# A change to a kernel

A Trainium2 kernel in Tile for eight cores. Each change is traced through the code before it is run; then its result is given, and at the end why.

## The inputs

From the reference program:

~~~python
kernel_name = 'mk_early_fusion_d1_tok_img2048_r4_1f2298'
~~~

The reference program's inputs, by name, type and shape, before any split over the cores:

~~~text
x: bfloat16 [8, 256, 64, 2]
txt: bfloat16 [8, 128, 512]
L0_tok_log_dt: bfloat16 [256]
L0_tok_log_w_real: bfloat16 [256, 64]
L0_tok_w_imag: bfloat16 [256, 64]
L0_attn_W_to_kv: bfloat16 [128, 512]
L0_attn_W_compress: bfloat16 [64, 128]
L0_attn_ln_gamma: bfloat16 [64]
L0_attn_ln_beta: bfloat16 [64]
L0_attn_W_q_comp: bfloat16 [64, 64]
L0_attn_W_kv_comp: bfloat16 [128, 64]
L0_attn_W_comp2lat: bfloat16 [128, 64]
L0_attn_W_out_res: bfloat16 [512, 128]
L0_attn_b_out_res: bfloat16 [512]
L0_ffn_gate_weight: bfloat16 [8, 512]
L0_ffn_gate_w: bfloat16 [8, 352, 512]
L0_ffn_up_w: bfloat16 [8, 352, 512]
L0_ffn_down_w: bfloat16 [8, 512, 352]
L0_ffn_sh_gate_w: bfloat16 [704, 512]
L0_ffn_sh_up_w: bfloat16 [704, 512]
L0_ffn_sh_down_w: bfloat16 [512, 704]
~~~

## The kernel

This version passes the check below. Parts that the changes do not touch are left out, as marked.

~~~python
import math
import ml_dtypes
import numpy as np
from concourse import mybir
BF = mybir.dt.bfloat16
F32 = mybir.dt.float32
AF = mybir.ActivationFunctionType
ALU = mybir.AluOpType
AX = mybir.AxisListType
GROUPS = [list(range(8))]
ALL = ("core_a", "core_b", "hbm")
T = 384
TOK = 256
HS = 32
D = 512
F = 352
FS = 704
NE = 8
MAGIC = 12582912.0
def input_shard_spec():
    return {
        "x": (None, ALL, None, None),
# ... lines 23 to 33 left out
def _bf(a):
    return np.ascontiguousarray(np.asarray(a, np.float32)).astype(ml_dtypes.bfloat16)
# ... lines 36 to 77 left out
CB = {}
# ... lines 79 to 82 left out
CBW = _o
def kernel(tc, ins, outs):
# ... lines 85 to 87 left out
    C = {k: nc.inline_tensor(v, name="cst_" + k) for k, v in _consts().items()}
    LNEXP = "natural_log_exp_and_others"
    with tc.sbuf_pool(name="sb", bufs=1) as sb, tc.psum_pool(name="ps", bufs=8) as pp:
        sa_cm = tc.tile_pool(name="sa", bufs=1)
        sa = sa_cm.__enter__()
        def st(shape, dt, name):
            return sb.tile(shape, dt, name=name)
        def sx(shape, dt, name, tag=None):
            return sa.tile(shape, dt, name=name, tag=tag or name)
        def ps(name, dt=F32, cols=None):
            cols = cols or (512 if dt == F32 else 1024)
            return pp.tile([128, cols], dt, name=name, tag="ps")
# ... lines 100 to 107 left out
        A = sx([98, 128], BF, "A")
# ... lines 109 to 137 left out
        K_ = {n: cbt[:, a:b] for n, (a, b) in CB.items()}
# ... lines 139 to 147 left out
        wc2 = sx([128, 64], BF, "wc2")
# ... lines 149 to 151 left out
        wo = st([65, 512], BF, "wo")
# ... lines 153 to 155 left out
        with tc.manual_schedule(engines={mybir.EngineType.PE, mybir.EngineType.Activation, mybir.EngineType.DVE, mybir.EngineType.Pool}):
# ... lines 157 to 160 left out
            dtp = sx([32, 1], F32, "dtp")
            dve.tensor_scalar(out=dtp[:], in0=dt_[:], scalar1=1.0 / (2 * math.pi), scalar2=None, op0=ALU.mult)
            def dup(ap, n=32):
                return ap.unsqueeze(2).to_broadcast([n, 64, 2])
            def dd(ap):
                return ap.rearrange("p (n r) -> p n r", r=2)
            S_ = sx([64, 128], BF, "S_")
            sg = sx([32, 64], F32, "sg")
            sh_ = sx([32, 64], BF, "sh_")
            dve.tensor_scalar(out=sg[:], in0=wr[:], scalar1=dt_[:, 0:1], scalar2=None, op0=ALU.mult)
            dve.tensor_copy(out=sh_[:], in_=sg[:])
            act.copy(out=dd(S_[0:32, :]), in_=dup(sh_[:]))
            dve.tensor_tensor(out=dd(S_[32:64, :]), in0=dup(sg[:]), in1=dup(sh_[:]), op=ALU.subtract)
            ph = sx([32, 64], F32, "ph")
            hi = sx([32, 64], BF, "hi")
            r1 = sx([32, 64], F32, "r1")
            mid = sx([32, 64], BF, "mid")
            dve.tensor_scalar(out=ph[:], in0=wim[:], scalar1=dtp[:, 0:1], scalar2=None, op0=ALU.mult)
            dve.tensor_copy(out=hi[:], in_=ph[:])
            act.copy(out=dd(A[0:32, :]), in_=dup(hi[:]))
            dve.tensor_tensor(out=r1[:], in0=ph[:], in1=hi[:], op=ALU.subtract)
            dve.tensor_copy(out=mid[:], in_=r1[:])
            act.copy(out=dd(A[32:64, :]), in_=dup(mid[:]))
            dve.tensor_tensor(out=dd(A[64:96, :]), in0=dup(r1[:]), in1=dup(mid[:]), op=ALU.subtract)
            sga, sgk = ps("sga"), ps("sgk")
            pe.matmul(sga[:, 0:512], lhsT=S_[:], rhs=kx[0:64, 0, 0:512], start=True, stop=True)
            pe.matmul(sgk[:, 0:288], lhsT=S_[:], rhs=kx[0:64, 0, 512:800], start=True, stop=True)
            xa = [ps("xa0"), ps("xa1")]
            xk = [ps("xk0"), ps("xk1")]
            for j in range(2):
                pe.matmul(xa[j][:, 0:512], lhsT=A[:], rhs=kx[:, j, 0:512], start=True, stop=True)
            for j in range(2):
                pe.matmul(xk[j][:, 0:288], lhsT=A[:], rhs=kx[:, j, 512:800], start=True, stop=True)
            mg = sx([128, 24, HS], BF, "mg")
            mgo = sx([128, HS], F32, "mgo")
# ... lines 196 to 202 left out
            dve.tensor_tensor(out=w2[:, 1], in0=wim[0:32], in1=wim[0:32], op=ALU.mult)
            dve.tensor_tensor(out=w2[:, 0], in0=w2[:, 0], in1=w2[:, 1], op=ALU.add)
            dve.reciprocal(out=w2[:, 1], in_=w2[:, 0])
            Rr = sx([128, 2, 800], F32, "Rr", "rg")
            t2 = sx([128, 2, 800], F32, "t2")
            act.activation(out=Rr[:, 1, 0:512], in_=xa[1][:, 0:512], func=AF.Copy, bias=MAGIC)
            act.activation(out=Rr[:, 1, 512:800], in_=xk[1][:, 0:288], func=AF.Copy, bias=MAGIC)
            act.preload_act_table(AF.Sin)
            for (x, a, b) in ((xa, 0, 512), (xk, 512, 800)):
                dve.tensor_scalar(out=Rr[:, 0, a:b], in0=x[0][:, 0:b - a], scalar1=MAGIC, scalar2=None, op0=ALU.add)
                for j in range(2):
                    dve.scalar_tensor_tensor(out=t2[:, j, a:b], in0=Rr[:, j, a:b], scalar=MAGIC, in1=x[j][:, 0:b - a],
                                             op0=ALU.subtract, op1=ALU.subtract)
            SGU = st([128, 8, 768], BF, "SGU")
            pool.memset(SGU[:, :, FS:768], 0.0)
            SGUv = SGU[:, :, 0:FS].rearrange("p k (r f) -> p k r f", r=NE)
            GT = st([128, 4, NE, F], BF, "GT")
            UT = st([128, 4, NE, F], BF, "UT")
            DT = st([128, 8, 28, 64], BF, "DT")
            o512 = st([128, 128], BF, "o512")
            pool.memset(o512[:], 1.0 / 512)
            sq64 = st([128, 64], BF, "sq64")
            pool.memset(sq64[0:64, :], 1.0 / 64)
            pool.memset(sq64[64:128, :], -1.0 / 64)
            mneg = st([128, 128], BF, "mneg")
            pool.memset(mneg[64:128, :], -1.0 / 64)
            SE = math.sqrt(1e-5)
            scv = st([128, 1], F32, "scv")
            pool.memset(scv[0:64, :], 1.0)
            pool.memset(scv[64:128, :], SE)
            e10 = st([128, 2], F32, "e10")
            pool.memset(e10[:, 0:1], 1e-10)
            pool.memset(e10[:, 1:2], 1e-5)
            vv = st([128, 3, 128], BF, "vv")
            oT = st([65, T], BF, "oT")
            ch = st([65, T], BF, "ch")
            wccA = st([128, 4, 128], BF, "wccA")
            pool.memset(wccA[:, :, 64:128], 1.0 / 512)
            dt_o = st([128, 28, 64], BF, "dt_o")
            pool.memset(dt_o[64:128, 27, :], 0.0)
            rw = sx([32, 64], F32, "rw")
            pool.tensor_scalar(out=rw[:], in0=w2[:, 1], scalar1=-1.0, scalar2=None, op0=ALU.mult)
            pool.tensor_tensor(out=nat[:, 0], in0=dup(wr[0:32]), in1=dup(rw[:]), op=ALU.mult)
            pool.tensor_tensor(out=nat[:, 1], in0=dup(wim[0:32]), in1=dup(rw[:]), op=ALU.mult)
            xd = sx([128, 2, 2, 64, 2], BF, "xd")
            for t in range(2):
                for r in range(2):
                    pool.tensor_scalar(out=xd[:, t, r], in0=xs[:, t, :, r].unsqueeze(2).to_broadcast([128, 64, 2]),
                                       scalar1=2.0, scalar2=None, op0=ALU.mult)
            s_ = sx([128, 2, 24, HS], BF, "s_", "stu")
            so = sx([128, 2, HS], F32, "so")
            sf = s_[:].rearrange("p j l h -> p j (l h)")
            SC = -2 * math.pi
# ... lines 256 to 260 left out
            wps = ps("wps", BF)
            for j, src in enumerate((sg_n, su_n)):
                for k in range(4):
                    o = 88 * (4 * j + k)
                    pe.transpose(wps[:, o:o + 88], src[:, 128 * k:128 * k + 128], ident[0:88, 0:88])
            gt_o = sx([128, 4, F], BF, "gt_o")
            ut_o = sx([128, 4, F], BF, "ut_o")
            wpg = []
            for src in (wg_n, wu_n):
                for kk in range(2):
                    wp = ps("wp", BF)
                    wpg.append(wp)
                    for k2 in range(2):
                        k = 2 * kk + k2
                        for a, n in ((0, 128), (1, 128), (2, 96)):
                            pe.transpose(wp[:, F * k2 + 128 * a:F * k2 + 128 * a + n],
                                         src[0:n, a, 128 * k:128 * k + 128], ident[0:n, 0:n])
            def gu_out(dst, q):
                act.copy(out=dst[:, 2 * (q % 2):2 * (q % 2) + 2, :], in_=wpg[q][:, 0:2 * F].rearrange("p (k f) -> p k f", k=2))
            dnf = dn_n[:].rearrange("p e f -> p (e f)")
            def dt_mm(j0, j1):
                wp = ps("wpd", BF)
                for j in range(j0, j1):
                    n = 64 if j == 27 else 128
                    s__ = dnf[:, 128 * j:128 * j + 128] if j < 22 else sd_n[:, 128 * (j - 22):128 * (j - 22) + n]
                    pe.transpose(wp[0:n, 64 * (j - j0):64 * (j - j0) + 64], s__, ident[0:64, 0:64])
                return wp
            def dt_out(wp, base, j0, j1):
                je = min(j1, 27)
                act.copy(out=dt_o[:, j0:je, :].rearrange("p a b -> p (a b)"), in_=wp[:, 64 * (j0 - base):64 * (je - base)])
                if j1 == 28:
                    act.copy(out=dt_o[0:64, 27, :], in_=wp[0:64, 64 * (27 - base):64 * (28 - base)])
            wpd1 = dt_mm(14, 28)
            cps = ps("cps", BF)
            for t in range(2):
                for r in range(2):
                    pe.transpose(cps[:, 256 * r + 128 * t:256 * r + 128 * t + 128], xd[:, t, r].rearrange("p n d -> p (n d)"), ident[:])
            cb = sx([128, 2, 8, HS], BF, "cb")
            act.copy(out=cb[:].rearrange("p a b c -> p (a b c)"), in_=cps[:, 0:512])
            act.copy(out=sgu_o[:].rearrange("p a b -> p (a b)"), in_=wps[:, 0:704])
            gu_out(gt_o, 0)
            gu_out(gt_o, 1)
            tg = sx([128, 2, 24, HS], BF, "tg")
            dve.tensor_tensor(out=tg[:, :, 0:16], in0=s_[:, :, 0:16], in1=mg[:, 0:16].unsqueeze(1).to_broadcast([128, 2, 16, HS]), op=ALU.mult)
# ... lines 305 to 308 left out
            kvm = sx([128, 1], F32, "kvm")
            act.activation(out=kvj[:], in_=wkv[:], func=AF.Copy, scale=-1.0 / D, accum_out=kvm[:])
            kvb = sx([128, 1], BF, "kvb")
            act.copy(out=kvb[:], in_=kvm[:])
            wtp = ps("wtp")
            pe.matmul(wtp[:, 0:64], lhsT=wcp[:], rhs=K_["cm"][0:64], start=True, stop=True)
            wcpT = sx([128, 64], BF, "wcpT")
            act.copy(out=wcpT[:], in_=wtp[:, 0:64])
            hx = st([128, 4, 128], BF, "hx")
            txp = ps("txp", BF)
            for k in range(4):
                pe.transpose(txp[:, 128 * k:128 * k + 128], txn[:, 128 * k:128 * k + 128], ident[:])
            wsp = ps("wsp")
            for k in range(4):
                o = slice(128 * k, 128 * k + 128)
                pe.matmul(wsp[:, o], lhsT=ident[:], rhs=wkv[:, o], start=True, stop=False)
                pe.matmul(wsp[:, o], lhsT=wor[:, k, :], rhs=ident[:], start=False, stop=True)
            gu_out(ut_o, 2)
            act.copy(out=hx[:].rearrange("p k t -> p (k t)"), in_=txp[:, 0:512])
            wccp = ps("wccp")
            for k in range(4):
                pe.matmul(wccp[:, 64 * k:64 * k + 64], lhsT=wkv[:, 128 * k:128 * k + 128], rhs=wcpT[:], start=True, stop=False)
                pe.matmul(wccp[:, 64 * k:64 * k + 64], lhsT=kvb[:].to_broadcast([128, 128]), rhs=wcpT[:], start=False, stop=True)
            gu_out(ut_o, 3)
            act.copy(out=wccA[:, :, 0:64], in_=wccp[:, 0:256].rearrange("p (a b) -> p a b", a=4))
            dt_out(wpd1, 14, 14, 28)
            hsq2 = st([128, 512], BF, "hsq2")
            act.activation(out=hsq2[:], in_=hx[:].rearrange("p k t -> p (k t)"), func=AF.Square, scale=SE)
            wsum = sx([128, 512], BF, "wsum")
            wsr = sx([128, 1], F32, "wsr")
            wsb = sx([128, 1], BF, "wsb")
            one = sx([128, 2, HS], F32, "one")
            dve.tensor_tensor(out=one[:], in0=so[:], in1=mgo[:].unsqueeze(1).to_broadcast([128, 2, HS]), op=ALU.mult)
            dve.tensor_scalar(out=one[:, 0], in0=one[:, 0], scalar1=-1.0, scalar2=None, op0=ALU.add)
            e2a = sx([128, 8, 8, HS], BF, "e2a")
            e2b = sx([128, 8, 8, HS], BF, "e2b", "eg")
            def outer(e, dst, j, a0, a1):
                n = a1 - a0
                e.tensor_tensor(out=dst[:, a0:a1], in0=tg[:, j, a0:a1].unsqueeze(2).to_broadcast([128, n, 8, HS]),
                                in1=tg[:, j, 8:16].unsqueeze(1).to_broadcast([128, n, 8, HS]), op=ALU.mult)
            PA, PE2 = 2, 3
            outer(pool, e2a, 0, 0, PE2)
            outer(pool, e2b, 1, 0, PE2)
            with tc.collective(replica_groups=GROUPS, shared_outs=[SGUv, GT[:, 0:2]], sems=2, stream="w0") as cc:
                for i, (o_, i_) in enumerate(((SGUv, sgu_o[:]), (GT[:, 0:2], gt_o[:, 0:2]))):
                    inc = cc.remote_dma_broadcast_einops(o_, i_, remote_sem=cc.sems[i], repeat="R p k f -> S p k R f")
                    cc.wait_inc(cc.sems[i], inc, acquire=[o_])
            outer(dve, e2a, 0, PE2, 8)
            outer(dve, e2b, 1, PE2, 8)
            pool.tensor_tensor(out=e2a[:, 0:PE2], in0=e2a[:, 0:PE2], in1=e2b[:, 0:PE2], op=ALU.add)
            dve.tensor_tensor(out=tg[:, :, 16:24], in0=s_[:, :, 16:24], in1=mg[:, 16:24].unsqueeze(1).to_broadcast([128, 2, 8, HS]), op=ALU.mult)
            iw = sx([128, 2, HS], F32, "iw")
# ... lines 361 to 365 left out
            dve.tensor_tensor(out=qq[:, 0], in0=tm[:, 0, 0], in1=tm[:, 1, 1], op=ALU.subtract)
            dve.tensor_tensor(out=qq[:, 1], in0=tm[:, 0, 1], in1=tm[:, 1, 0], op=ALU.add)
            dve.tensor_tensor(out=e2a[:, PE2:8], in0=e2a[:, PE2:8], in1=e2b[:, PE2:8], op=ALU.add)
            tu = sx([128, 2, 2, 8, HS], BF, "tu", "stu")
            for y in range(2):
# ... lines 371 to 373 left out
            dve.tensor_tensor(out=uv[:, 0], in0=tu[:, 0, 0], in1=tu[:, 1, 1], op=ALU.subtract)
            dve.tensor_tensor(out=uv[:, 1], in0=tu[:, 0, 1], in1=tu[:, 1, 0], op=ALU.add)
            g1 = sx([128, 8, 8, HS], BF, "g1", "rg")
            g2 = sx([128, 8, 8, HS], BF, "g2", "eg")
            def gprod(e, dst, j, k0, k1, h0, h1):
                n = k1 - k0
                sh = [128, n, 8, h1 - h0]
                e.tensor_tensor(out=dst[:, k0:k1, :, h0:h1], in0=cb[:, j, :, h0:h1].unsqueeze(1).to_broadcast(sh),
                                in1=uv[:, j, k0:k1, h0:h1].unsqueeze(2).to_broadcast(sh), op=ALU.mult)
            snd = sx([128, 8, 4, HS], BF, "snd")
            e2f = e2a[:].rearrange("p a b h -> p (a b) h")
            g1v = g1[:].rearrange("p (k s) c h -> p s k c h", s=2)
            def g_half(hh):
                h0, h1 = 16 * hh, 16 * hh + 16
                gprod(pool, g2, 1, 0, PA, h0, h1)
                gprod(dve, g1, 0, 0, 8, h0, h1)
                gprod(dve, g2, 1, PA, 8, h0, h1)
                pool.tensor_tensor(out=g1[:, 0:PA, :, h0:h1], in0=g1[:, 0:PA, :, h0:h1], in1=g2[:, 0:PA, :, h0:h1], op=ALU.subtract)
                dve.tensor_tensor(out=g1[:, PA:8, :, h0:h1], in0=g1[:, PA:8, :, h0:h1], in1=g2[:, PA:8, :, h0:h1], op=ALU.subtract)
            def kp_half(hh):
                h0 = 16 * hh
                kp = ps("kp%d" % hh)
                for h in range(16):
                    for s in range(2):
                        pe.matmul(kp[64 * s:64 * s + 64, 32 * h:32 * h + 32], lhsT=e2f[:, :, h0 + h],
                                  rhs=g1v[:, s, :, :, h0 + h], start=True, stop=True)
                kps.append(kp)
            kps = []
            def snd_half(hh):
                src = kps[hh][:].rearrange("p (h k c) -> p c k h", h=16, k=4)
                if hh == 0:
                    dve.tensor_copy(out=snd[:, :, :, 0:16], in_=src)
                else:
                    dve.tensor_copy(out=snd[:, 0:4, :, 16:32], in_=src[:, 0:4])
                    act.copy(out=snd[:, 4:8, :, 16:32], in_=src[:, 4:8])
            qk = st([128, 3, T], BF, "qk")
            mt = st([128, T], BF, "mt")
            def hpart(k, lo, n):
                if lo >= TOK:
                    return hx[:, k, lo - TOK:lo - TOK + n]
                return rcv[:, lo // HS:(lo + n) // HS, k, :]
            def norm_qkv(lo):
                n = 128
                sl_ = slice(lo, lo + n)
# ... lines 418 to 421 left out
                if lo >= TOK:
                    hv = [hsq2[:, 128 * k:128 * k + 128] for k in range(4)]
                else:
                    hsq = st([128, 512], BF, "hsq%d" % i)
                    hq = hsq[:].rearrange("p (r k h) -> p r k h", r=4, k=4)
# ... lines 427 to 433 left out
                if lo >= TOK:
                    act.copy(out=mt[64:128, sl_], in_=ccp[64:128, 0:n])
                yield
                vp = ps("vp")
                for k in range(4):
                    pe.matmul(vp[0:64, 0:n], lhsT=o512[:, 0:64], rhs=hv[k], start=(k == 0), stop=False)
                pe.matmul(vp[0:64, 0:n], lhsT=sq64[:], rhs=sq[:], start=False, stop=True)
                yield
                lnv = st([64, n], F32, "lnv%d" % i)
# ... lines 443 to 445 left out
                if lo < TOK:
                    act.copy(out=mt[64:128, sl_], in_=ccp[64:128, 0:n])
                yield
                dve.tensor_tensor(out=ch[0:64, sl_], in0=ccp[0:64, 0:n], in1=srs[:], op=ALU.mult)
                yield
                qp = ps("qp")
                for j in range(3):
                    pe.matmul(qp[:, n * j:n * j + n], lhsT=wqkv[:, 128 * j:128 * j + 128], rhs=ch[:, sl_], start=True, stop=True)
                pe.matmul(qp[:, 384:448], lhsT=ch[:, sl_], rhs=wqkv[:, 384:448], start=True, stop=True)
                dve.tensor_tensor(out=qk[:, 0:3, sl_], in0=qp[:, 0:384].rearrange("p (j t) -> p j t", j=3),
                                  in1=K_["cs3"].rearrange("p (j t) -> p j t", j=3)[:, :, sl_], op=ALU.mult)
                yield
                act.copy(out=vv[:, i, 0:64], in_=qp[:, 384:448])
                yield
            def adv(g, n):
                for _ in range(n):
                    next(g)
            tx = norm_qkv(TOK)
            n0 = norm_qkv(0)
            n1 = norm_qkv(128)
            next(tx)
            g_half(0)
            kp_half(0)
            next(tx)
            g_half(1)
            pool.memset(ch[64:65, :], 1.0)
            pool.memset(oT[64:65, :], 1.0)
            pool.memset(vv[:, :, 64:128], 1.0)
            wom = sx([65, 1], F32, "wom")
            woc = st([65, 512], BF, "woc")
            dve.tensor_reduce(out=wom[64:65], in_=wo[64:65, :], axis=AX.X, op=ALU.add)
            dve.tensor_scalar(out=wom[64:65], in0=wom[64:65], scalar1=-1.0 / D, scalar2=None, op0=ALU.mult)
            dve.tensor_scalar(out=woc[64:65, :], in0=wo[64:65, :], scalar1=wom[64:65, 0:1], scalar2=None, op0=ALU.add)
            snd_half(0)
            act.activation(out=wsum[:], in_=wsp[:], func=AF.Copy, accum_out=wsr[:])
            act.copy(out=wsb[:], in_=wsr[:])
            act.preload_act_table_set(LNEXP)
            wqg = sx([64, 65], BF, "wqg")
            wkg = sx([128, 65], BF, "wkg")
            wj = sx([128, 2, 64], F32, "wj")
            wjs = sx([128, 2], F32, "wjs")
            for j, (n, w, g) in enumerate(((64, wq, wqg), (128, wkvc, wkg))):
                dve.tensor_tensor(out=g[:, 0:64], in0=w[:], in1=gb[0:n, 0], op=ALU.mult)
                dve.tensor_tensor(out=wj[0:n, j], in0=w[:], in1=gb[0:n, 1], op=ALU.mult)
            for j, (n, g) in enumerate(((64, wqg), (128, wkg))):
                dve.tensor_reduce(out=wjs[0:n, j:j + 1], in_=wj[0:n, j], axis=AX.X, op=ALU.add)
            for j, (n, g) in enumerate(((64, wqg), (128, wkg))):
                dve.tensor_copy(out=g[:, 64:65], in_=wjs[0:n, j:j + 1])
            kp_half(1)
            snd_half(1)
            next(tx)
            next(tx)
            rcv = st([128, 8, 4, HS], BF, "rcv")
            with tc.collective(replica_groups=GROUPS, shared_outs=[rcv[:]], sems=1, stream="tok") as cc:
                inc = cc.remote_dma_broadcast_einops(
                    rcv[:].rearrange("p r k h -> p r (k h)"), snd[:].rearrange("p c k h -> p c (k h)"),
                    remote_sem=cc.sems[0], rearrange="R p S f -> S p R f")
                cc.wait_inc(cc.sems[0], inc, acquire=[rcv[:]])
            with tc.collective(replica_groups=GROUPS, shared_outs=[GT[:, 2:4], UT[:], DT[:, :, 14:28]], sems=3, stream="w1") as cc:
                for i, (o_, i_, pat) in enumerate((
                        (GT[:, 2:4], gt_o[:, 2:4], "R p k f -> S p k R f"),
                        (UT[:], ut_o[:], "R p k f -> S p k R f"),
                        (DT[:, :, 14:28].rearrange("p r j h -> p r (j h)"), dt_o[:, 14:28].rearrange("p j h -> p (j h)"), "R p f -> S p R f"))):
                    inc = cc.remote_dma_broadcast_einops(o_, i_, remote_sem=cc.sems[i], repeat=pat)
                    cc.wait_inc(cc.sems[i], inc, acquire=[o_])
            qkvp = ps("qkvp")
            pe.matmul(qkvp[0:65, 0:128], lhsT=wqg[:], rhs=K_["rq"][0:64], start=True, stop=True)
            pe.matmul(qkvp[0:65, 128:448], lhsT=wkg[:], rhs=K_["rk"], start=True, stop=True)
            wqkv = st([65, 448], BF, "wqkv")
            act.copy(out=wqkv[:], in_=qkvp[0:65, 0:448])
            wop = ps("wop")
            womp = ps("womp")
            pe.matmul(womp[0:64, 0:1], lhsT=wc2[:], rhs=wsb[:], start=True, stop=True)
            pe.matmul(wop[0:64, :], lhsT=wc2[:], rhs=wsum[:], start=True, stop=True)
            gwp = ps("gwp", BF)
            for k in range(4):
                pe.transpose(gwp[:, 8 * k:8 * k + 8], gw_n[:, 128 * k:128 * k + 128], ident[0:8, 0:8])
            gwT = st([128, 4, 8], BF, "gwT")
            act.copy(out=wo[0:64, :], in_=wop[0:64, :])
            next(tx)
            dve.tensor_scalar(out=wom[0:64], in0=womp[0:64, 0:1], scalar1=-1.0 / D, scalar2=None, op0=ALU.mult)
            dve.tensor_scalar(out=woc[0:64, :], in0=wop[0:64, :], scalar1=wom[0:64, 0:1], scalar2=None, op0=ALU.add)
            next(tx)
            next(tx)
            hs = st([128, 4, TOK], BF, "hs")
            for k in range(4):
                pool.tensor_copy(out=hs[:, k].rearrange("p (r h) -> p r h", r=8), in_=rcv[:, :, k, :])
            mx = st([128, 3], BF, "mx")
            def softmax_mm(i, s__):
                n = 128 * (i + 1)
                qi = qk[:, 0, 128 * i:n]
                pe.matmul(s__, lhsT=qi, rhs=qk[:, 1, 0:n], start=True, stop=False)
                pe.matmul(s__, lhsT=qi, rhs=qk[:, 2, 0:n], start=False, stop=False)
                pe.matmul(s__[:, n - 128:n], lhsT=ident[:], rhs=K_["mask"], start=False, stop=True)
            def softmax_rd(i, s__):
                dve.tensor_reduce(out=mx[:, i:i + 1], in_=s__, axis=AX.X, op=ALU.max)
            def softmax_mx(i, s__):
                softmax_mm(i, s__)
                softmax_rd(i, s__)
            def scores_t(j, t0, dst, first):
                for r in (1, 2):
                    pe.matmul(dst, lhsT=qk[:, r, 128 * j:128 * j + 128], rhs=qk[:, 0, t0:T if t0 else 128], start=(r == 1 and first), stop=False)
                if 128 * j >= t0:
                    o = 128 * j - t0
                    pe.matmul(dst[:, o:o + 128] if t0 == 0 else dst[:, 0:128], lhsT=K_["mask"], rhs=ident[:], start=False, stop=False)
            def minus_mx(i, dst, last):
                pe.matmul(dst, lhsT=mx[:, i:i + 1].to_broadcast([128, 128]), rhs=K_["nident"], start=False, stop=last)
            lns = st([128, 128], F32, "lns")
            rin = st([64, T], F32, "rin")
            adv(n0, 3)
            adv(n1, 1)
            adv(n0, 1)
            wpd0 = dt_mm(0, 14)
            adv(n1, 1)
            adv(n0, 2)
            adv(n1, 2)
            adv(n0, 1)
            s0 = ps("s0")
            softmax_mx(0, s0[:, 0:128])
            sT0 = ps("sT0")
            scores_t(0, 0, sT0[:, 0:128], True)
            minus_mx(0, sT0[:, 0:128], True)
            dt_out(wpd0, 0, 0, 7)
            adv(n1, 2)
            pT0 = st([128, 128], BF, "pT0")
            act.activation(out=pT0[:], in_=sT0[:, 0:128], func=AF.Exp, scale=0.125)
            dt_out(wpd0, 0, 7, 14)
            act.copy(out=gwT[:].rearrange("p a b -> p (a b)"), in_=gwp[:, 0:32])
            ov0 = ps("ov0")
            pe.matmul(ov0[:, 0:128], lhsT=vv[:, 0, :], rhs=pT0[:], start=True, stop=True)
            hc0 = [ps("hc0a"), ps("hc0b")]
            for k in range(4):
                o_ = hc0[k // 2][:, 128 * (k % 2):128 * (k % 2) + 128]
                pe.matmul(o_, lhsT=ident[:], rhs=hpart(k, 0, 128), start=(k % 2 == 0), stop=False)
                pe.matmul(o_, lhsT=mneg[64:128, :], rhs=mt[64:128, 0:128], start=False, stop=False)
            act.activation(out=lns[64:128, 0:128], in_=ov0[64:128, 0:128], func=AF.Ln)
            act.activation(out=rin[:, 0:128], in_=lns[64:128, 0:128], func=AF.Exp, scale=-1.0)
            next(n1)
            dve.tensor_tensor(out=oT[0:64, 0:128], in0=ov0[0:64, 0:128], in1=rin[:, 0:128], op=ALU.mult)
            for k in range(4):
                pe.matmul(hc0[k // 2][:, 128 * (k % 2):128 * (k % 2) + 128], lhsT=woc[:, 128 * k:128 * k + 128], rhs=oT[:, 0:128], start=False, stop=(k % 2 == 1))
            h20 = st([128, 512], BF, "h20")
            hq0 = st([128, 512], BF, "hq0")
            act.activation(out=hq0[:, 0:256], in_=hc0[0][:, 0:256], func=AF.Square)
# ... lines 590 to 606 left out
            sTa, sTb = ps("sTa"), ps("sTb")
            scores_t(0, 128, sTa[:, 0:256], True)
            scores_t(1, 128, sTa[:, 256:512], False)
            for r in (1, 2):
                pe.matmul(sTb[:, 0:128], lhsT=qk[:, r, 256:384], rhs=qk[:, 0, 256:384], start=(r == 1), stop=False)
            pe.matmul(sTb[:, 0:128], lhsT=K_["mask"], rhs=ident[:], start=False, stop=False)
            sa_cm.__exit__(None, None, None)
            lb_cm = tc.tile_pool(name="lb", bufs=1, reuse_waits="tile")
            lb = lb_cm.__enter__()
            fw_cm = tc.tile_pool(name="fw", bufs=3)
            fw = fw_cm.__enter__()
            wbb = lb.tile([128, NE, T], BF, name="wbb")
            at = lb.tile([128, 28, T], BF, name="at")
            N1 = TOK
            def router(i0, m, x):
# ... lines 622 to 636 left out
                ls = st([128, m], F32, "ls" + nm)
                dve.tensor_reduce(out=ls[:], in_=le[:], axis=AX.X, op=ALU.add)
                dve.reciprocal(out=ls[:], in_=ls[:])
                mk = st([128, m, 8], F32, "mk" + nm)
# ... lines 641 to 650 left out
                wdr = nc.dram_tensor("wdr" + nm, [8, 128 * m], BF)
# ... lines 652 to 656 left out
            hcs = []
            def hc_pre(kk):
                hc = ps("hc")
                hcs.append(hc)
                for k2 in range(2):
                    k = 2 * kk + k2
                    o_ = hc[:, 256 * k2:256 * k2 + 256]
                    pe.matmul(o_[:, 0:128], lhsT=ident[:], rhs=hpart(k, 128, 128), start=(k2 == 0), stop=False)
                    pe.matmul(o_[:, 128:256], lhsT=ident[:], rhs=hpart(k, 256, 128), start=False, stop=False)
                    pe.matmul(o_, lhsT=mneg[64:128, :], rhs=mt[64:128, 128:T], start=False, stop=False)
            def hc_post(kk):
                for k2 in range(2):
                    k = 2 * kk + k2
                    pe.matmul(hcs[kk][:, 256 * k2:256 * k2 + 256], lhsT=woc[:, 128 * k:128 * k + 128], rhs=oT[:, 128:T], start=False, stop=(k2 == 1))
            def hc_out(kk):
                dve.tensor_copy(out=h21[:, 2 * kk:2 * kk + 2, :], in_=hcs[kk][:].rearrange("p (k t) -> p k t", k=2))
                act.activation(out=hq1[:, 2 * kk:2 * kk + 2, :], in_=hcs[kk][:].rearrange("p (k t) -> p k t", k=2), func=AF.Square)
            gtf = GT[:].rearrange("p k r f -> p k (r f)")
            utf = UT[:].rearrange("p k r f -> p k (r f)")
            order = list(range(22, 28)) + list(range(14, 22)) + list(range(14))
            def wts(jb, k, up):
                if jb >= 22:
                    return SGU[:, (4 if up else 0) + k, 128 * (jb - 22):128 * (jb - 22) + 128]
                return (utf if up else gtf)[:, k, 128 * jb:128 * jb + 128]
            def gate_up(bank, jbs, x):
                for up in range(2):
                    for q, jb in enumerate(jbs):
                        o = 256 * up + 128 * q
                        for k in range(4):
                            pe.matmul(bank[:, o:o + 128], lhsT=wts(jb, k, up), rhs=x[:, k, :], start=(k == 0), stop=(k == 3))
            def scale_w(e, jb, t0, t1):
                e0, e1 = 128 * jb // F, (128 * jb + 127) // F
                cut = F * e1 - 128 * jb if e1 > e0 else 128
                for a, b, x in {128: [(0, 128, e0)], 96: [(0, 96, e0), (96, 128, e1)], 64: [(0, 64, e0), (64, 128, e1)],
                                32: [(0, 32, e0), (32, 64, e1), (64, 128, e1)]}[cut]:
                    e.tensor_tensor(out=at[a:b, jb, t0:t1], in0=at[a:b, jb, t0:t1], in1=wbb[a:b, x, t0:t1], op=ALU.mult)
            fo = lb.tile([128, 3, 512], BF, name="fo")
            fin = lb.tile([128, 3, 8, 512], BF, name="fin")
            def unit(i, u, x):
# ... lines 696 to 700 left out
                sl = fw.tile([128, 256], BF, name="sl")
                if i == 0:
                    act.activation(out=sl[:], in_=gu[:, 0:256], func=AF.Tanh, scale=0.5)
                    sg_ = fw.tile([128, 256], BF, name="sg_")
                    dve.scalar_tensor_tensor(out=sg_[:], in0=sl[:], scalar=1.0, in1=gu[:, 0:256], op0=ALU.add, op1=ALU.mult)
                    dve.scalar_tensor_tensor(out=dst, in0=sg_[:].rearrange("p (j t) -> p j t", j=2), scalar=0.5, in1=up_, op0=ALU.mult, op1=ALU.mult)
                else:
                    act.activation(out=sl[:], in_=gu[:, 0:256], func=AF.Silu)
                    dve.tensor_tensor(out=dst, in0=up_, in1=sl[:].rearrange("p (j t) -> p j t", j=2), op=ALU.mult)
            def scale_unit(e, i, u):
                jb = order[2 * u]
                if jb >= 22:
                    return
                e0, e1 = 128 * jb // F, (128 * jb + 255) // F
                if e0 == e1:
                    sl_ = slice(128 * i, 128 * i + 128)
                    e.tensor_tensor(out=at[:, jb:jb + 2, sl_], in0=at[:, jb:jb + 2, sl_],
                                    in1=wbb[:, e0, sl_].unsqueeze(1).to_broadcast([128, 2, 128]), op=ALU.mult)
                else:
                    for j in (jb, jb + 1):
                        scale_w(e, j, 128 * i, 128 * i + 128)
            def down(pi, i, a, b):
# ... lines 723 to 725 left out
                for k in range(a // 128, b // 128):
                    pe.matmul(y[:, 128 * k - a:128 * k - a + 128], lhsT=hx[:, k, :] if i == 2 else hs[:, k, tk], rhs=ident[:], start=(k == a // 128), stop=False)
                pe.matmul(y[:, 0:b - a], lhsT=oT[:, tk], rhs=wo[:, a:b], start=False, stop=False)
                for idx, jb in enumerate(order):
                    if idx in (14, 24):
                        yield
# ... lines 732 to 734 left out
                with tc.collective(replica_groups=GROUPS, shared_outs=[fin[:, i, :, a:b]], sems=1, stream="o%d" % pi) as cc:
                    inc = cc.remote_dma_broadcast_einops(fin[:, i, :, a:b], fo[:, i, a:b], remote_sem=cc.sems[0], repeat="R p f -> S p R f")
                    cc.wait_inc(cc.sems[0], inc, acquire=[fin[:, i, :, a:b]])
                sp.dma_start(out=out[:, tk, a:b].rearrange("r p d -> p r d"), in_=fin[:, i, :, a:b])
            r0 = router(0, 1, x20)
# ... lines 740 to 768 left out
            with tc.collective(replica_groups=GROUPS, shared_outs=[DT[:, :, 0:14]], sems=1, stream="w2") as cc:
                inc = cc.remote_dma_broadcast_einops(DT[:, :, 0:14].rearrange("p r j h -> p r (j h)"), dt_o[:, 0:14].rearrange("p j h -> p (j h)"),
                                                     remote_sem=cc.sems[0], repeat="R p f -> S p R f")
                cc.wait_inc(cc.sems[0], inc, acquire=[DT[:, :, 0:14]])
            hc_out(0)
            hc_out(1)
# ... lines 775 to 816 left out
~~~

## The check

Each version is built for the chip and then run in the instruction-level simulator with its race detector on. The run must end, and the outputs must be finite and agree with the reference within bounds. A version can fail by a data race, a semaphore race, a deadlock, NaN or inf, wrong values, a read of memory that it has not written, or a refusal by the build. The simulator fills memory that was never written with NaN and refuses most reads of bytes that still belong to an earlier tile. Tile gives a tile its slot at its first write; tiles of one tag take their slots in the order in which the code first writes them, while other ready work may be reordered; a deadlock over slots is found when the kernel is built.

## Change 1, to the kernel above

~~~diff
--- before.py
+++ after.py
@@ -225,6 +225,7 @@
             pool.memset(sq64[0:64, :], 1.0 / 64)
             pool.memset(sq64[64:128, :], -1.0 / 64)
             mneg = st([128, 128], BF, "mneg")
+            pool.memset(mneg[0:64, :], 0.0)
             pool.memset(mneg[64:128, :], -1.0 / 64)
             SE = math.sqrt(1e-5)
             scv = st([128, 1], F32, "scv")
@@ -285,12 +286,12 @@
                     s__ = dnf[:, 128 * j:128 * j + 128] if j < 22 else sd_n[:, 128 * (j - 22):128 * (j - 22) + n]
                     pe.transpose(wp[0:n, 64 * (j - j0):64 * (j - j0) + 64], s__, ident[0:64, 0:64])
                 return wp
-            def dt_out(wp, base, j0, j1):
+            def dt_out(wp, base, j0, j1, cp=None):
+                cp = cp or act.copy
                 je = min(j1, 27)
-                act.copy(out=dt_o[:, j0:je, :].rearrange("p a b -> p (a b)"), in_=wp[:, 64 * (j0 - base):64 * (je - base)])
+                cp(out=dt_o[:, j0:je, :].rearrange("p a b -> p (a b)"), in_=wp[:, 64 * (j0 - base):64 * (je - base)])
                 if j1 == 28:
-                    act.copy(out=dt_o[0:64, 27, :], in_=wp[0:64, 64 * (27 - base):64 * (28 - base)])
-            wpd1 = dt_mm(14, 28)
+                    cp(out=dt_o[0:64, 27, :], in_=wp[0:64, 64 * (27 - base):64 * (28 - base)])
             cps = ps("cps", BF)
             for t in range(2):
                 for r in range(2):
@@ -331,7 +332,6 @@
                 pe.matmul(wccp[:, 64 * k:64 * k + 64], lhsT=kvb[:].to_broadcast([128, 128]), rhs=wcpT[:], start=False, stop=True)
             gu_out(ut_o, 3)
             act.copy(out=wccA[:, :, 0:64], in_=wccp[:, 0:256].rearrange("p (a b) -> p a b", a=4))
-            dt_out(wpd1, 14, 14, 28)
             hsq2 = st([128, 512], BF, "hsq2")
             act.activation(out=hsq2[:], in_=hx[:].rearrange("p k t -> p (k t)"), func=AF.Square, scale=SE)
             wsum = sx([128, 512], BF, "wsum")
@@ -382,7 +382,6 @@
                                 in1=uv[:, j, k0:k1, h0:h1].unsqueeze(2).to_broadcast(sh), op=ALU.mult)
             snd = sx([128, 8, 4, HS], BF, "snd")
             e2f = e2a[:].rearrange("p a b h -> p (a b) h")
-            g1v = g1[:].rearrange("p (k s) c h -> p s k c h", s=2)
             def g_half(hh):
                 h0, h1 = 16 * hh, 16 * hh + 16
                 gprod(pool, g2, 1, 0, PA, h0, h1)
@@ -390,22 +389,18 @@
                 gprod(dve, g2, 1, PA, 8, h0, h1)
                 pool.tensor_tensor(out=g1[:, 0:PA, :, h0:h1], in0=g1[:, 0:PA, :, h0:h1], in1=g2[:, 0:PA, :, h0:h1], op=ALU.subtract)
                 dve.tensor_tensor(out=g1[:, PA:8, :, h0:h1], in0=g1[:, PA:8, :, h0:h1], in1=g2[:, PA:8, :, h0:h1], op=ALU.subtract)
+            kps = []
             def kp_half(hh):
-                h0 = 16 * hh
-                kp = ps("kp%d" % hh)
-                for h in range(16):
-                    for s in range(2):
-                        pe.matmul(kp[64 * s:64 * s + 64, 32 * h:32 * h + 32], lhsT=e2f[:, :, h0 + h],
-                                  rhs=g1v[:, s, :, :, h0 + h], start=True, stop=True)
-                kps.append(kp)
-            kps = []
-            def snd_half(hh):
-                src = kps[hh][:].rearrange("p (h k c) -> p c k h", h=16, k=4)
-                if hh == 0:
-                    dve.tensor_copy(out=snd[:, :, :, 0:16], in_=src)
-                else:
-                    dve.tensor_copy(out=snd[:, 0:4, :, 16:32], in_=src[:, 0:4])
-                    act.copy(out=snd[:, 4:8, :, 16:32], in_=src[:, 4:8])
+                for q in range(2):
+                    kp = ps("kp%d%d" % (hh, q))
+                    kps.append(kp)
+                    for h in range(8):
+                        hg = 16 * hh + 8 * q + h
+                        pe.matmul(kp[0:64, 64 * h:64 * h + 64], lhsT=e2f[:, :, hg], rhs=g1[:, :, :, hg], start=True, stop=True)
+            def snd_q(q, cp):
+                src = kps[q][0:64, :].rearrange("p (h k s c) -> p s c k h", h=8, k=4, s=2)
+                for s in range(2):
+                    cp(out=snd[64 * s:64 * s + 64, :, :, 8 * q:8 * q + 8], in_=src[:, s])
             qk = st([128, 3, T], BF, "qk")
             mt = st([128, T], BF, "mt")
             def hpart(k, lo, n):
@@ -471,15 +466,13 @@
             pool.memset(ch[64:65, :], 1.0)
             pool.memset(oT[64:65, :], 1.0)
             pool.memset(vv[:, :, 64:128], 1.0)
-            wom = sx([65, 1], F32, "wom")
-            woc = st([65, 512], BF, "woc")
-            dve.tensor_reduce(out=wom[64:65], in_=wo[64:65, :], axis=AX.X, op=ALU.add)
-            dve.tensor_scalar(out=wom[64:65], in0=wom[64:65], scalar1=-1.0 / D, scalar2=None, op0=ALU.mult)
-            dve.tensor_scalar(out=woc[64:65, :], in0=wo[64:65, :], scalar1=wom[64:65, 0:1], scalar2=None, op0=ALU.add)
-            snd_half(0)
-            act.activation(out=wsum[:], in_=wsp[:], func=AF.Copy, accum_out=wsr[:])
-            act.copy(out=wsb[:], in_=wsr[:])
+            pool.memset(mt[0:64, :], 0.0)
+            snd_q(1, act.copy)
             act.preload_act_table_set(LNEXP)
+            snd_q(0, dve.tensor_copy)
+            kp_half(1)
+            snd_q(2, dve.tensor_copy)
+            snd_q(3, act.copy)
             wqg = sx([64, 65], BF, "wqg")
             wkg = sx([128, 65], BF, "wkg")
             wj = sx([128, 2, 64], F32, "wj")
@@ -491,42 +484,44 @@
                 dve.tensor_reduce(out=wjs[0:n, j:j + 1], in_=wj[0:n, j], axis=AX.X, op=ALU.add)
             for j, (n, g) in enumerate(((64, wqg), (128, wkg))):
                 dve.tensor_copy(out=g[:, 64:65], in_=wjs[0:n, j:j + 1])
-            kp_half(1)
-            snd_half(1)
+            wom = sx([65, 1], F32, "wom")
+            woc = st([65, 512], BF, "woc")
+            dve.tensor_reduce(out=wom[64:65], in_=wo[64:65, :], axis=AX.X, op=ALU.add)
+            dve.tensor_scalar(out=wom[64:65], in0=wom[64:65], scalar1=-1.0 / D, scalar2=None, op0=ALU.mult)
+            dve.tensor_scalar(out=woc[64:65, :], in0=wo[64:65, :], scalar1=wom[64:65, 0:1], scalar2=None, op0=ALU.add)
             next(tx)
             next(tx)
+            act.activation(out=wsum[:], in_=wsp[:], func=AF.Copy, accum_out=wsr[:])
+            act.copy(out=wsb[:], in_=wsr[:])
             rcv = st([128, 8, 4, HS], BF, "rcv")
             with tc.collective(replica_groups=GROUPS, shared_outs=[rcv[:]], sems=1, stream="tok") as cc:
                 inc = cc.remote_dma_broadcast_einops(
                     rcv[:].rearrange("p r k h -> p r (k h)"), snd[:].rearrange("p c k h -> p c (k h)"),
                     remote_sem=cc.sems[0], rearrange="R p S f -> S p R f")
                 cc.wait_inc(cc.sems[0], inc, acquire=[rcv[:]])
-            with tc.collective(replica_groups=GROUPS, shared_outs=[GT[:, 2:4], UT[:], DT[:, :, 14:28]], sems=3, stream="w1") as cc:
-                for i, (o_, i_, pat) in enumerate((
-                        (GT[:, 2:4], gt_o[:, 2:4], "R p k f -> S p k R f"),
-                        (UT[:], ut_o[:], "R p k f -> S p k R f"),
-                        (DT[:, :, 14:28].rearrange("p r j h -> p r (j h)"), dt_o[:, 14:28].rearrange("p j h -> p (j h)"), "R p f -> S p R f"))):
-                    inc = cc.remote_dma_broadcast_einops(o_, i_, remote_sem=cc.sems[i], repeat=pat)
+            with tc.collective(replica_groups=GROUPS, shared_outs=[GT[:, 2:4], UT[:]], sems=2, stream="w1") as cc:
+                for i, (o_, i_) in enumerate(((GT[:, 2:4], gt_o[:, 2:4]), (UT[:], ut_o[:]))):
+                    inc = cc.remote_dma_broadcast_einops(o_, i_, remote_sem=cc.sems[i], repeat="R p k f -> S p k R f")
                     cc.wait_inc(cc.sems[i], inc, acquire=[o_])
             qkvp = ps("qkvp")
             pe.matmul(qkvp[0:65, 0:128], lhsT=wqg[:], rhs=K_["rq"][0:64], start=True, stop=True)
             pe.matmul(qkvp[0:65, 128:448], lhsT=wkg[:], rhs=K_["rk"], start=True, stop=True)
+            pe.matmul(qkvp[0:64, 448:449], lhsT=wc2[:], rhs=wsb[:], start=True, stop=True)
             wqkv = st([65, 448], BF, "wqkv")
             act.copy(out=wqkv[:], in_=qkvp[0:65, 0:448])
             wop = ps("wop")
-            womp = ps("womp")
-            pe.matmul(womp[0:64, 0:1], lhsT=wc2[:], rhs=wsb[:], start=True, stop=True)
             pe.matmul(wop[0:64, :], lhsT=wc2[:], rhs=wsum[:], start=True, stop=True)
+            next(tx)
             gwp = ps("gwp", BF)
             for k in range(4):
                 pe.transpose(gwp[:, 8 * k:8 * k + 8], gw_n[:, 128 * k:128 * k + 128], ident[0:8, 0:8])
             gwT = st([128, 4, 8], BF, "gwT")
             act.copy(out=wo[0:64, :], in_=wop[0:64, :])
+            dve.tensor_scalar(out=wom[0:64], in0=qkvp[0:64, 448:449], scalar1=-1.0 / D, scalar2=None, op0=ALU.mult)
             next(tx)
-            dve.tensor_scalar(out=wom[0:64], in0=womp[0:64, 0:1], scalar1=-1.0 / D, scalar2=None, op0=ALU.mult)
-            dve.tensor_scalar(out=woc[0:64, :], in0=wop[0:64, :], scalar1=wom[0:64, 0:1], scalar2=None, op0=ALU.add)
+            dve.tensor_scalar(out=woc[0:64, :], in0=wo[0:64, :], scalar1=wom[0:64, 0:1], scalar2=None, op0=ALU.add)
             next(tx)
-            next(tx)
+            wpd1 = dt_mm(14, 28)
             hs = st([128, 4, TOK], BF, "hs")
             for k in range(4):
                 pool.tensor_copy(out=hs[:, k].rearrange("p (r h) -> p r h", r=8), in_=rcv[:, :, k, :])
@@ -552,14 +547,21 @@
                 pe.matmul(dst, lhsT=mx[:, i:i + 1].to_broadcast([128, 128]), rhs=K_["nident"], start=False, stop=last)
             lns = st([128, 128], F32, "lns")
             rin = st([64, T], F32, "rin")
-            adv(n0, 3)
+            adv(n0, 2)
+            next(n1)
+            adv(n0, 2)
+            dt_out(wpd1, 14, 14, 22, dve.tensor_copy)
+            wpd0 = dt_mm(0, 14)
             adv(n1, 1)
             adv(n0, 1)
-            wpd0 = dt_mm(0, 14)
-            adv(n1, 1)
-            adv(n0, 2)
+            dt_out(wpd1, 14, 22, 28, dve.tensor_copy)
+            adv(n0, 1)
             adv(n1, 2)
             adv(n0, 1)
+            with tc.collective(replica_groups=GROUPS, shared_outs=[DT[:, :, 14:28]], sems=1, stream="w3") as cc:
+                inc = cc.remote_dma_broadcast_einops(DT[:, :, 14:28].rearrange("p r j h -> p r (j h)"), dt_o[:, 14:28].rearrange("p j h -> p (j h)"),
+                                                     remote_sem=cc.sems[0], repeat="R p f -> S p R f")
+                cc.wait_inc(cc.sems[0], inc, acquire=[DT[:, :, 14:28]])
             s0 = ps("s0")
             softmax_mx(0, s0[:, 0:128])
             sT0 = ps("sT0")
@@ -577,7 +579,7 @@
             for k in range(4):
                 o_ = hc0[k // 2][:, 128 * (k % 2):128 * (k % 2) + 128]
                 pe.matmul(o_, lhsT=ident[:], rhs=hpart(k, 0, 128), start=(k % 2 == 0), stop=False)
-                pe.matmul(o_, lhsT=mneg[64:128, :], rhs=mt[64:128, 0:128], start=False, stop=False)
+                pe.matmul(o_, lhsT=mneg[:], rhs=mt[:, 0:128], start=False, stop=False)
             act.activation(out=lns[64:128, 0:128], in_=ov0[64:128, 0:128], func=AF.Ln)
             act.activation(out=rin[:, 0:128], in_=lns[64:128, 0:128], func=AF.Exp, scale=-1.0)
             next(n1)
@@ -663,7 +665,7 @@
                     o_ = hc[:, 256 * k2:256 * k2 + 256]
                     pe.matmul(o_[:, 0:128], lhsT=ident[:], rhs=hpart(k, 128, 128), start=(k2 == 0), stop=False)
                     pe.matmul(o_[:, 128:256], lhsT=ident[:], rhs=hpart(k, 256, 128), start=False, stop=False)
-                    pe.matmul(o_, lhsT=mneg[64:128, :], rhs=mt[64:128, 128:T], start=False, stop=False)
+                    pe.matmul(o_, lhsT=mneg[:], rhs=mt[:, 128:T], start=False, stop=False)
             def hc_post(kk):
                 for k2 in range(2):
                     k = 2 * kk + k2
~~~

### Trace

1. Hunks in diff order.
   - `mneg[0:64]` gets a Pool memset of 0.0.
   - `dt_out` gets a `cp` argument; `wpd1 = dt_mm(14, 28)` and its `dt_out` leave their early places.
   - `g1v` goes. `kp_half` makes two PSUM tiles per half (`kp00`, `kp01`, `kp10`, `kp11`), each written in rows 0:64. `snd_half` becomes `snd_q`.
   - `mt[0:64]` gets a Pool memset. The `snd` copies, the table preload, the `wom`/`woc` row 64 work and `wsum`/`wsb` are reordered.
   - The `w1` collective drops to two sems; a new stream `w3` carries `DT[:, :, 14:28]`.
   - `womp` goes; its column moves to `qkvp[0:64, 448:449]`. `woc[0:64]` reads `wo` instead of `wop`. One `next(tx)` moves before `gwp`; `wpd1` is made after the last one.
   - The `n0`/`n1` interleaving changes, with `wpd1` drained by DVE in two parts.
   - The mean matmuls use all of `mneg` and `mt`.

2. Index map of `kp`. The old write put rows at `64 * s` and columns at 32h + 8k + c, from `g1` row k*2+s. The new rhs `g1[:, :, :, hg]` is [128, 8, 8], so a column is 64h + 8*(2k+s) + c. `"p (h k s c) -> p s c k h"` with h=8, k=4, s=2 gives 64h + 16k + 8s + c, which is the same number. First trip: hh=0, q=0, h=0 gives hg=0, columns 0:64. Middle: hh=0, q=1, h=3 gives hg=11, columns 192:256 of `kps[1]`. Last: hh=1, q=1, h=7 gives hg=31, columns 448:512 of `kps[3]`. `snd_q(q)` writes h range 8q:8q+8, so q=3 is 24:32, and both s halves of `snd` are filled. Shapes on both sides are [64, 8, 4, 8]. All 32 h columns are written before the `tok` send.

3. Operands of `snd_q`. Is a copy from PSUM partitions 0:64 to SBUF partitions 64:128 legal? The kernel already shifts partitions between input and output: `rin[:, 0:128]` comes from `lns[64:128, 0:128]`, and `A[32:64, :]` from `mid[:]` on rows 0:31. The pattern has three free dims, as the old copy had. Rows 64:128 of the `kp` banks are never written, but only `kps[q][0:64, :]` is read.

4. Does the half order hold? `g_half(0)` computes h 0:16 and `kp_half(0)` reads hg 0..15. `kp_half(1)` comes after `g_half(1)` and reads 16..31. `snd_q(1)` and `snd_q(0)` come after `kp_half(0)`, and `snd_q(2)`, `snd_q(3)` after `kp_half(1)`. The list index 2*hh+q matches the append order.

5. PSUM slots: can eight slots run out with the releasing reader later in code? Before `kp00`, tiles `wps`, the four `wp`, `cps`, `wtp`, `txp` and `wccp` have had their reads. Live are `wsp` (until `wsum`) and the text `ccp`. With `kp00` and `kp01` that is 4. Both are read before `kp10`, so again 4, then `vp` on top: at most 5. `qkvp`, `wop`, `gwp`, the text `qp` and `wpd1` follow as `wsp`, `ccp`, `wop`, `qkvp` drain.

6. In the `n0`/`n1` part: `gwp`, `wpd1`, `ccp` of `n0`, `ccp` of `n1`, and `vp` of `n0` make 5. When `wpd0` is written, `vp` has been read if its reader sits in the lnv stage (hidden lines), so 5 or 6. The second `dt_out` frees `wpd1` before the `qp` of `n0`. At `s0` and `sT0` the live set is about `gwp`, `wpd0`, `ccp` of `n1`, `s0`, `sT0`. No point comes near 8 on the printed tiles.

7. Would strict rotation change that? `gwp` stays live past `s0`, and roughly eight tiles are first written between them both before and after the change. Since the old order already had such a distance, slots come from a free pool rather than a fixed turn, and the live count of steps 5 and 6 is what matters.

8. Generator counts. `tx`: 1+1+2+1+1+1 = 7, as before. `n0`: 2+2+1+1+1 = 7, before 3+1+2+1 = 7. `n1`: 1+1+2+2+1 = 7, before 1+1+2+2+1 = 7. Six yields are printed, so one lies in hidden lines of norm_qkv; no generator runs past its end. The `qp` step of `tx` is the sixth, after `wqkv` is written. For `n0` it is the sixth as well, before `softmax_mx(0, ...)` reads `qk`; `vv` of block 0 is the seventh, before `ov0`. For `n1` the mt copy (fourth step) precedes `hc_pre`, and its seventh comes at `next(n1)`.

9. `qkvp` with three groups. Columns 0:128, 128:448 and 448:449 are disjoint, 449 fp32 of 512, one bank. Does the third `start=True` destroy the first two? The Trainium skill's PSUM page states that `first_mm` clears bits, not data, and each of these groups is a single matmul, so nothing later accumulates. The readers are ACT (`wqkv`, columns 0:448) and DVE (`wom`, column 448) in one bank. Both lie in one tile, and Tile serializes same-bank pairs of two engines; the old `wop` pair of readers had the same form. `wsb` is written by ACT before this matmul in code, from `wsr`.

10. `woc[0:64]` now reads bf16 `wo[0:64]`, written by ACT from `wop` just before. It adds one bf16 rounding ahead of a result that is rounded to bf16 anyway, and `wom` is still produced first. Row 64 of `woc` and `wom` is written earlier, before use. This is a small numeric change, far from a wrong formula.

11. Full-height mean matmul. Who writes `mt[0:64]` and `mneg[0:64]`? `pool.memset(mt[0:64, :], 0.0)` covers all 384 columns, and the new `mneg` memset covers all 128. Both precede the `hc0` matmuls, and 0*0 adds nothing. `mt[64:128]` is filled by three copies: columns 256:384 from `tx`, 0:128 from `n0`, 128:256 from `n1`. No NaN enters.

12. `dt_o` blocks 14..27. First call: `dt_o[:, 14:22]` from `wp[:, 0:512]`. Second: je=27, `dt_o[:, 22:27]` from 512:832, then `dt_o[0:64, 27]` from 832:896. Rows 64:128 of block 27 keep the Pool memset. 896 bf16 columns fit the 1024 of the bank. DVE may read bf16 from PSUM. `dn_n` was already read this late by `dt_mm(0, 14)`; `sd_n` is now read later, and whether it shares a tag is in lines left out, yet `sa` closes well after.

13. The collectives. `w1` uses `cc.sems[0]` and `[1]` with sems=2; `w3` uses `cc.sems[0]` with sems=1. The total is unchanged. Does a send start before its source is complete? `w3` stands after both `dt_out` calls, and Tile orders it on `dt_o`. `w2` fills the other slice, `DT[:, :, 0:14]`, and every core has the same order. down reads DT later, after the acquire of each slice. How many streams are allowed, the Trainium skill does not say; nothing printed bounds it.

14. ACT tables. Copies after `act.preload_act_table_set(LNEXP)` are Copy functions, which the ScalarE page places in every set as filler. `wsum` with Copy and an accumulator output therefore works there too.

15. Cycles among engines: PE, ACT, DVE and Pool follow code order, and every moved reader still follows its writer in code, so no cycle shows.

16. Weighing. No fault was found. The riskiest new access is the shared `qkvp` bank, closed by single-matmul groups on disjoint columns with tracked readers. Next is the late `sd_n` read in `dt_mm(14, 28)`, ahead of `sa_cm.__exit__`, with its tag unseen. The forecast is a pass.

Verdict before the run: it passes the check (chance of passing: 82 in 100).

### Result

The version passed the check.

## Why change 1 passed

A near version read memory that it had not written, or went out of bounds:

~~~text
concourse.bass_interp.WorkerFailure: Worker process crashed during simulation: 1 (exit code 1), 6 (exit code 1), 7 (exit code 1), 8 (exit code 1)
Worker 1 raised RuntimeError: Attempt to read data for sbuf tensor dt_o_242 (id: 60) accessed memory that's partially uninitialized
(The other workers' errors are in this exception's `raised`, and on stderr.)
~~~

From that version to this one:

~~~diff
--- before.py
+++ after.py
@@ -500,10 +500,7 @@
                     remote_sem=cc.sems[0], rearrange="R p S f -> S p R f")
                 cc.wait_inc(cc.sems[0], inc, acquire=[rcv[:]])
-            with tc.collective(replica_groups=GROUPS, shared_outs=[GT[:, 2:4], UT[:], DT[:, :, 14:28]], sems=3, stream="w1") as cc:
-                for i, (o_, i_, pat) in enumerate((
-                        (GT[:, 2:4], gt_o[:, 2:4], "R p k f -> S p k R f"),
-                        (UT[:], ut_o[:], "R p k f -> S p k R f"),
-                        (DT[:, :, 14:28].rearrange("p r j h -> p r (j h)"), dt_o[:, 14:28].rearrange("p j h -> p (j h)"), "R p f -> S p R f"))):
-                    inc = cc.remote_dma_broadcast_einops(o_, i_, remote_sem=cc.sems[i], repeat=pat)
+            with tc.collective(replica_groups=GROUPS, shared_outs=[GT[:, 2:4], UT[:]], sems=2, stream="w1") as cc:
+                for i, (o_, i_) in enumerate(((GT[:, 2:4], gt_o[:, 2:4]), (UT[:], ut_o[:]))):
+                    inc = cc.remote_dma_broadcast_einops(o_, i_, remote_sem=cc.sems[i], repeat="R p k f -> S p k R f")
                     cc.wait_inc(cc.sems[i], inc, acquire=[o_])
             qkvp = ps("qkvp")
@@ -562,4 +559,8 @@
             adv(n1, 2)
             adv(n0, 1)
+            with tc.collective(replica_groups=GROUPS, shared_outs=[DT[:, :, 14:28]], sems=1, stream="w3") as cc:
+                inc = cc.remote_dma_broadcast_einops(DT[:, :, 14:28].rearrange("p r j h -> p r (j h)"), dt_o[:, 14:28].rearrange("p j h -> p (j h)"),
+                                                     remote_sem=cc.sems[0], repeat="R p f -> S p R f")
+                cc.wait_inc(cc.sems[0], inc, acquire=[DT[:, :, 14:28]])
             s0 = ps("s0")
             softmax_mx(0, s0[:, 0:128])
~~~

The easiest place to break was the send of `dt_o[:, 14:28]`. The change moves `wpd1 = dt_mm(14, 28)` behind the last `next(tx)` and drains it with two `dt_out(wpd1, ...)` calls among the `n0`/`n1` steps, both later in code than stream `w1`. In the near version `w1` still carried the `DT[:, :, 14:28]` part, so the send read `dt_o` blocks 14..27 before any copy had filled them. Only `pool.memset(dt_o[64:128, 27, :], 0.0)` had written there, which fits "dt_o_242 ... partially uninitialized".

Tile orders a read after the writes that precede it in code; a later write becomes one that must wait for the read. So no wait could have saved the near version.

Here `w1` sends only `gt_o[:, 2:4]` and `ut_o`, and the new `w3` stands after `dt_out(wpd1, 14, 22, 28, dve.tensor_copy)`. The two calls write 14:22, 22:27 and rows 0:64 of 27; the memset supplies the rest. Later reads of `DT[:, :, 14:28]` wait through `acquire=[DT[:, :, 14:28]]`. The rule comes from the code's order and the message.

On a chip. No chip run of this version is shown, and a pass in the simulator leaves that open.

The trace in hindsight. Steps 12 and 13 decided it: the block coverage and `w3` "after both `dt_out` calls".

Step 5's "at most 5" holds on the printed tiles: `wsp`, the text `ccp`, `kp10`, `kp11` and `vp` make 5. The later `qkvp`, `wop`, `gwp`, the text `qp` and `wpd1`, for which it gives no count, do not bring more than that live at once in code order. The build and the run bear that out, as they do the generator counts of step 8, the partition shift of step 3 and the stream count of step 13.

Step 7's "roughly eight tiles" between `gwp` and `s0` is an estimate: on the tiles that can be told from the printed lines it is 7 before the change and 8 after. Its free-pool conclusion is right, since Tile allocates slots from a free pool. Steps 6, 8 and 12 rested partly on left-out lines of norm_qkv and the loads.

To carry over. When a producer is moved later in the code, check each send that reads its buffer: the send must stand after every write of the bytes it carries, since Tile does not hold a read for a write that comes later in code.
